# A change to a kernel

A Trainium2 kernel in raw Bass. Each change is traced through the code before it is run; then its result is given, and at the end why.

## The inputs

The reference program's inputs, by name, type and shape:

~~~text
x: float32 [1024, 512]
src: int32 [17408]
dst: int32 [17408]
L0_gnn_W: float32 [512, 512]
L0_gnn_b: float32 [512]
L0_gnn_diffusion_weights: float32 [4]
L0_ffn_Wg: float32 [512, 64]
L0_ffn_bg: float32 [64]
L0_ffn_W1: float32 [64, 512, 256]
L0_ffn_b1: float32 [64, 256]
L0_ffn_W2: float32 [64, 256, 512]
L0_ffn_b2: float32 [64, 512]
L0_ffn_gamma: float32 [512]
L0_ffn_beta: float32 [512]
L1_gnn_W1: float32 [512, 1024]
L1_gnn_att_src1: float32 [8, 128]
L1_gnn_att_dst1: float32 [8, 128]
L1_gnn_b1: float32 [1024]
L1_gnn_W2: float32 [1024, 512]
L1_gnn_att_src2: float32 [8, 64]
L1_gnn_att_dst2: float32 [8, 64]
L1_gnn_b2: float32 [512]
L1_ffn_Wr: float32 [512, 8]
L1_ffn_br: float32 [8]
L1_ffn_W1: float32 [8, 512, 256]
L1_ffn_b1: float32 [8, 256]
L1_ffn_W2: float32 [8, 256, 512]
L1_ffn_b2: float32 [8, 512]
~~~

## The kernel

This version passes the check below. Parts that the changes do not touch are left out, as marked.

~~~python
from contextlib import ExitStack
import concourse.bass as bass
from concourse import mybir
ALU = mybir.AluOpType
ACT = mybir.ActivationFunctionType
F32 = mybir.dt.float32
F32R = mybir.dt.float32r
BF16 = mybir.dt.bfloat16
F16 = mybir.dt.float16
I32 = mybir.dt.int32
U32 = mybir.dt.uint32
X = mybir.AxisListType.X
RMAX = bass.bass_isa.ReduceOp.max
P = 128
KIB = 1024
# ... lines 16 to 18 left out
def build(nc, ins, out):
    x_d, src_d, dst_d = ins["x"], ins["src"], ins["dst"]
    N, D = x_d.shape
    E = src_d.shape[0]
    NT = N // P
    KD = D // P
# ... lines 25 to 28 left out
    TOPK = 2
    HEADS, CH1 = ins["L1_gnn_att_src1"].shape
    CH2 = ins["L1_gnn_att_src2"].shape[1]
    F1 = HEADS * CH1
    KF = F1 // P
    EC = 4
    EP = EC * P
    EQ = E // EP
    assert E % EP == 0 and EQ <= P and N == 8 * P
    ctx = ExitStack()
    with ctx:
        used = []
        def sem(name):
            used.append(nc.alloc_semaphore(name))
            return used[-1]
# ... lines 44 to 49 left out
        def place(name, shape, dt, at):
            return nc.alloc_sbuf_tensor_at(name, shape, dt, offset=BASE + at)
# ... lines 52 to 54 left out
        PS = ctx.enter_context(nc.psum_tensor("PS", [P, 8, 512], F32))
        x = place("x_res", [P, NT, D], F32, 0)
        xln = place("xln", [P, NT, D], F32, 16 * KIB)
        xT = place("xT", [P, KD, N], F32, 32 * KIB)
# ... lines 59 to 61 left out
        ident = place("ident", [P, P], F32, 98 * KIB)
        onesb = place("onesb", [P, P], BF16, 98 * KIB + 512)
        before = place("before", [P, P], BF16, 98 * KIB + 768)
# ... lines 65 to 84 left out
        def bcast(v, n):
            return v.rearrange("(o n) -> o n", o=1).to_broadcast([P, n])
        def within(value, least, most):
            return nc.s_assert_within(value, least, most,
                                      skip_runtime_bounds_check_because="it follows from the loop's bounds")
# ... lines 90 to 96 stand in the diff
            with nc.Block() as block:
                @block.vector
                def _(dve):
                    n = [0]
                    def link(ins):
                        n[0] += 1
                        ins.then_inc(s_chain, 1)
                        dve.wait_ge(s_chain, n[0])
                    if loaded is not None:
                        dve.wait_ge(loaded, 16)
                    for t in range(NT):
                        last = dve.bn_stats(st[:, t, :], src[:, t, :])
                    link(last)
                    for t in range(NT):
                        last = dve.bn_aggr(mv[:, t, :], st[:, t, :])
# ... lines 112 to 119 left out
                    for t in range(NT):
                        dve.tensor_scalar(xln[:, t, :], src[:, t, :], mv[:, t, 0:1], rs[:, t:t + 1],
# ... lines 122 to 127 stand in the diff
                        act.wait_ge(s_turned, t + 1)
                        act.copy(xT[:, :, t * P:(t + 1) * P],
# ... lines 130 to 135 stand in the diff
                            pe.wait_ge(s_moved, t - 1)
                        for k in range(KD):
                            last = pe.transpose(PS[:, t % 2, k * P:(k + 1) * P], xln[:, t, k * P:(k + 1) * P],
                                                ident[:])
                        last.then_inc(s_turned, 1)
# ... lines 141 to 162 left out
        rows = place("rows", [1, 6, NT], F32, 206 * KIB + 256)
# ... lines 164 to 168 left out
        def by_tile(a, t):
            return a[:, :, t * P:(t + 1) * P]
# ... lines 171 to 176 left out
        s_chain, s_chp = sem("prep_chain"), sem("prep_chain_pool")
        s_stat, s_sqrt, s_rs, s_norm = (sem("ln0_" + k) for k in ("stat", "sqrt", "rs", "norm"))
        s_xt, s_xtm, s_h0, s_hi0, s_lo0 = (sem("h0_" + k) for k in ("turned", "moved", "sum", "hi", "lo"))
# ... lines 180 to 182 left out
            def _(sp):
                sp.dma_start(dstq[:], dst_d.rearrange("(q e) -> q e", e=EP)).then_inc(s_in_e, 16)
                sp.dma_start(srcq[:], src_d.rearrange("(q e) -> q e", e=EP)).then_inc(s_in_e, 16)
                sp.dma_start(x[:], x_d.rearrange("(t p) d -> p t d", p=P)).then_inc(s_in_x, 16)
                sp.dma_start(W0[:], ins["L0_gnn_W"].rearrange("(k p) n -> p k n", p=P)).then_inc(s_in_w, 16)
                sp.dma_start(b0[:], bcast(ins["L0_gnn_b"], D)).then_inc(s_in_w, 16)
                sp.dma_start(wdiff[:], bcast(ins["L0_gnn_diffusion_weights"], STEPS + 1)).then_inc(s_in_w, 16)
# ... lines 190 to 426 left out
        lo = [place("lo0", [P, NT, D], F32R, 128 * KIB), place("lo1", [P, NT, D], F32R, 32 * KIB)]
        acc = place("acc", [P, NT, D], F32, 176 * KIB)
        least1 = place("least1", [P, 2, N], F32, 192 * KIB)
        cur = place("cur", [P, 2, D], F32, 202 * KIB)
        phase()
# ... lines 432 to 440 stand in the diff
                    pool.tensor_scalar(least1[:, s % 2, :], CT[:, s, :], 1.0, None, ALU.max).then_inc(s_one, 1)
                    pool.tensor_scalar(CT[:, s, :], CT[:, s, :], 0.0, NEG, ALU.is_equal, ALU.mult
                                       ).then_inc(s_none, 1)
            @block.tensor
            def _(pe):
                for i in range(1, STEPS + 1):
# ... lines 447 to 449 left out
                    for t in range(NT):
# ... lines 451 to 459 left out
                        mm.then_inc(s_sum, 1)
            @block.scalar
            def _(act):
                for i in range(1, STEPS + 1):
                    for t in range(NT):
                        n = (i - 1) * NT + t
                        act.wait_ge(s_sum, n + 1)
# ... lines 467 to 513 left out
        def routing(name, X0, K, logits_w, bias_d, b2_d, flat, NB, xs, xln, xT, sb, prefetch, vectors=None):
            s_w, s_log, s_logm, s_exp, s_pick = (sem(f"{name}_{k}") for k in ("w", "logits", "moved", "exp", "pick"))
            s_rank, s_pos, s_jt, s_sc, s_behind = (sem(f"{name}_{k}") for k in ("rank", "pos", "jtab", "scattered", "behind"))
            s_chain, s_lead, s_gate = sem(name + "_chain"), sem(name + "_lead"), sem(name + "_gate")
# ... lines 518 to 521 left out
            sw, swT, cnt, nb, cum, beg = sb["sw"], sb["swT"], sb["cnt"], sb["nb"], sb["cum"], sb["beg"]
            first, more, off, offo, nbi = sb["first"], sb["more"], sb["off"], sb["offo"], sb["nbi"]
            G, MG, pos, posi = sb["G"], sb["MG"], sb["pos"], sb["posi"]
            jtab, c0, c1, own, owni, start, starti = (
                sb[k] for k in ("jtab", "c0", "c1", "own", "owni", "start", "starti"))
# ... lines 527 to 549 stand in the diff
                            pool.indirect_dma_start(xs, bass.IndirectOffsetOnAxis(posi[:, t, k:k + 1], 0),
                                                    xln[:, t, :], None).then_inc(s_sc, 16)
                    pool.wait_ge(s_sc, 16 * NT * K)
                @block.tensor
                def _(pe):
                    pe.wait_ge(s_w, 48)
                    for t in range(NT):
                        if t >= 2:
                            pe.wait_ge(s_logm, t - 1)
                        for k in range(KD):
                            mm = pe.matmul(PS[:, t % 2, 0:X0], xT[:, k, t * P:(t + 1) * P], wg[:, k, :],
# ... lines 561 to 568 stand in the diff
                        for j in range(min(t, NT)):
# ... lines 570 to 580 left out
                def _(act):
                    if K == 1:
                        act.wait_ge(s_lead, 1)
                        act.activation(sb["gate"][:], sm[:], ACT.Exp).then_inc(s_gate, 1)
                    for t in range(NT if K > 1 else 0):
                        act.wait_ge(s_ready, t + 1)
# ... lines 587 to 593 stand in the diff
                def _(dve):
                    n = [0]
                    def link(ins):
                        n[0] += 1
                        ins.then_inc(s_chain, 1)
                        dve.wait_ge(s_chain, n[0])
                    dve.wait_ge(s_w, 48)
# ... lines 601 to 634 left out
                    def summed(dst, src):
                        link(dve.tensor_tensor_scan(dst[:], src[:], src[:], 0.0, ALU.add, ALU.bypass))
# ... lines 637 to 675 left out
                        link(dve.tensor_copy(sb["rowsi"][:], beg[:]))
# ... lines 677 to 701 left out
        def router_buffers(tag, X0, K, NB, flat, at, scratch=None):
            NO = NB if flat else NB - X0
# ... lines 704 to 715 left out
            for group in (names, passing):
                if group is passing:
                    made["end"] = at
                    at = at if scratch is None else scratch[0]
                for k, (shape, dt) in group.items():
                    if k == "c0" and scratch is not None:
                        at = scratch[1]
# ... lines 723 to 732 left out
        r0 = router_buffers("r0", NX0, TOPK, NB0, False, 176 * KIB, (102 * KIB, 199 * KIB + 512))
        assert r0["end"] <= 199 * KIB + 512, r0["end"] / 1024
        WR = 8
        w1r = place("w1r", [P, WR, KD, H], F32, 112 * KIB)
        w2r = place("w2r", [P, WR, HC, D], F32, 144 * KIB)
        s_w0, s_w1 = ([lasting(f"x{n}_w{j}") for j in range(WR)] for n in (0, 1))
# ... lines 739 to 840 stand in the diff
        xgT = place("xgT", [P, 2, KD, P], F32, 42 * KIB)
        hT = place("hT", [P, 2, HC, P], F32, 110 * KIB)
        yo = place("yo", [P, 4, D], F32, 199 * KIB + 512)
# ... lines 844 to 853 left out
        def loop(eng, body):
            for j in range(WR):
                body(j, 0, j, False)
            with eng.Fori(1, NX0 // WR - 1) as g:
                for j in range(WR):
# ... lines 859 to 871 stand in the diff
                return slice(e, e + 1) if isinstance(e, int) else bass.ds(e, 1)
            with nc.Block() as block:
                @block.gpsimd
                def _(pool):
# ... lines 876 to 878 left out
                    LAG = 6
                    def fetch(e):
                        wait(pool, s_t, e - 3)
                        pool.indirect_dma_start(xg[:, e % 4, :], None, xs[0:rows, :], bass.IndirectOffsetOnAxis(
                            picked[:, e:e + 1], 0), bounds_check=rows - 1, oob_is_err=False).then_inc(s_xg[e % 4], 16)
                    def store(e):
                        pool.wait_ge(s_ym, e + 1)
                        pool.indirect_dma_start(ys[0:rows, :], bass.IndirectOffsetOnAxis(picked[:, e:e + 1], 0),
                                                yo[:, e % 4, :], None, bounds_check=rows - 1, oob_is_err=False
                                                ).then_inc(s_ys[e % 4], 16)
                    pool.wait_ge(s_clear, 1)
                    for e in range(blocks + LAG):
                        if e < blocks:
# ... lines 892 to 902 stand in the diff
                            sp.dma_start(xg[:, j % 4, :], xs[bass.ds(first_row(sp, table, e, rows), P), :]
                                         ).then_inc(s_xg[j % 4], 16)
                        ahead = e + WR // 2
                        if not isinstance(e, int):
                            ahead = within(sp.snap(ahead), 0, blocks - 1)
# ... lines 908 to 916 left out
                def _(pe):
                    pe.wait_ge(s_b1, 16)
# ... lines 919 to 921 left out
                    mm.then_inc(s_b1t, 1)
                    def turn(e, g, j):
                        pe.wait_ge(s_xg[j % 4], (g * (WR // 4) + j // 4 + 1) * 16)
# ... lines 925 to 954 left out
                def _(act):
# ... lines 956 to 977 left out
                    if picked is None:
                        store(blocks - 1, (blocks - 1) % 4)
                        act.wait_ge(s_ys[0], 16 * (blocks + 1))
                @block.vector
                def _(dve):
                    def turned(e, j):
                        dve.wait_ge(s_t, e + 1)
                        wait(dve, s_h, e - 1)
                        dve.tensor_copy(xgT[:, j % 2, :, :].rearrange("p k n -> p (k n)"), PS[:, j % 2, :]
                                        ).then_inc(s_tm, 1)
# ... lines 988 to 995 left out
                    def body(e, g, j, last):
                        if not last:
                            turned(e + 1, (j + 1) % 4)
                        if not (isinstance(e, int) and e == 0):
                            moved(e - 1, g * (WR // 4) + (j - 1) // 4, (j + 3) % 4)
                    loop(dve, body)
# ... lines 1002 to 1008 stand in the diff
        s_t, s_tm, s_h, s_hm, s_y, s_ym = (sem("x1_" + k) for k in ("t", "tm", "h", "hm", "y", "ym"))
        with nc.Block() as block:
# ... lines 1011 to 1017 left out
            def _(sp):
                def body(j):
# ... lines 1020 to 1022 left out
                    sp.dma_start(w1r[:, 0, :, :], ins["L0_ffn_W1"][bass.ds(e, 1)].rearrange(
                        "o (k p) h -> p (o k) h", p=P)).then_inc(s_w, 16)
                    sp.dma_start(w2r[:, 0, :, :], ins["L0_ffn_W2"][bass.ds(e, 1)].rearrange(
                        "o (k p) h -> p (o k) h", p=P)).then_inc(s_w, 16)
# ... lines 1027 to 1053 left out
            def _(act):
                def body(j):
                    e = act.value_load(owni[0:1, bass.ds(j, 1)], min_val=0, max_val=NX0 - 1)
                    act.wait_ge(s_h, j + 1)
                    for c in range(HC):
                        a = act.activation(hT[:, 0, c, :], PS[:, 2, c * P:(c + 1) * P], ACT.Relu,
                                           bias=b1T[:, c, bass.ds(e, 1)])
                    a.then_inc(s_hm, 1)
                each(act, body)
            @block.vector
            def _(dve):
                def body(j):
                    dve.wait_ge(s_t, j + 1)
                    dve.tensor_copy(xgT[:, 0, :, :].rearrange("p k n -> p (k n)"), PS[:, 0, :]).then_inc(s_tm, 1)
                    dve.wait_ge(s_y, j + 1)
                    dve.tensor_copy(yo[:, 0, :], PS[:, 4, :]).then_inc(s_ym, 1)
                each(dve, body)
# ... lines 1071 to 1077 stand in the diff
        W1t = [place("W1t0", [P, KD, FH1], F32, 161 * KIB), place("W1t1", [P, KD, FH1 // 2], F32, 169 * KIB),
               place("W1t2", [P, KD, FH1 // 2], F32, r0["M_at"])]
# ... lines 1080 to 1084 left out
        nmr2 = place("nmr2", [P, NT], F32, 97 * KIB + 448)
        st2 = place("st2", [P, NT, 6], F32, 97 * KIB + 480)
# ... lines 1087 to 1093 stand in the diff
        with nc.Block() as block:
# ... lines 1095 to 1101 stand in the diff
                sp.dma_start(W1t[2][:], W_d[:, :, FH1 + FH1 // 2:F1]).then_inc(s_w1t, 16)
            @block.gpsimd
            def _(pool):
                def gather(t):
                    if t >= 4:
                        pool.wait_ge(s_sum, t - 3)
# ... lines 1108 to 1138 stand in the diff
                        mm = pe.matmul(PS[:, 7, t * 2 * HEADS:(t + 1) * 2 * HEADS], xT[:, k, own], v1[:, k, :],
                                       start=(k == 0), stop=(k == KD - 1))
# ... lines 1141 to 1158 left out
            def _(act):
                def h_moved(t):
                    act.wait_ge(s_h, t + 1)
                    act.copy(h1[:, t, 0:HEADS // 2, 0:CH1],
                             PS[:, 4 + t % 2, :].rearrange("p (h c) -> p h c", c=CH1)).then_inc(s_hm, 1)
                    act.wait_ge(s_hq, t + 1)
                    q = slice(t % 2 * FH1 // 2, (t % 2 + 1) * FH1 // 2)
                    act.copy(h1[:, t, HEADS // 2:HEADS // 2 + 2, 0:CH1],
                             PS[:, 6, q].rearrange("p (h c) -> p h c", c=CH1)).then_inc(s_hqm, 1)
                def root(t):
# ... lines 1169 to 1187 stand in the diff
                def link(ins):
                    n[0] += 1
                    ins.then_inc(s_chain, 1)
                    dve.wait_ge(s_chain, n[0])
# ... lines 1192 to 1195 left out
                    link(dve.reciprocal(u, s))
                    link(dve.tensor_scalar(u, u, v, s, ALU.mult, ALU.add))
# ... lines 1198 to 1204 stand in the diff
                    dve.scalar_tensor_tensor(o, yb[:, t % 4, 1, :], top[:, t, 1:2], o, ALU.mult, ALU.add
                                             ).then_inc(s_sum, 1)
                    dve.wait_ge(s_sum, t + 1)
                    link(dve.bn_stats(st[:, t, :], o))
                    link(dve.bn_aggr(mv[:, t, :], st[:, t, :]))
                    dve.tensor_scalar(one(ve, t), mv[:, t, 1:2], LN_EPS, None, ALU.add).then_inc(s_stat, 1)
# ... lines 1211 to 1223 stand in the diff
                    dve.tensor_scalar(one(ve2, t), mv2[:, t, 1:2], LN_EPS, None, ALU.add).then_inc(s_stat2, 1)
                def scaled(t):
                    dve.wait_ge(s_sqrt2, t + 1)
                    rooted(one(ve2, t), one(sq2, t), one(tq2, t))
                    link(dve.tensor_scalar(one(tq2, t), one(tq2, t), 0.5, None, ALU.mult))
                    link(dve.reciprocal(one(rs2, t), one(tq2, t)))
                    dve.scalar_tensor_tensor(one(nmr2, t), mv2[:, t, 0:1], -1.0, one(rs2, t), ALU.mult, ALU.mult
# ... lines 1231 to 1242 stand in the diff
        as02 = place("as02", [P, NT, HEADS], F32, 97 * KIB + 256)
# ... lines 1244 to 1265 left out
        def attend(tag, KI, CH, xT, W, W_d, v, h, bias_d, adr, qdr, final):
            F = HEADS * CH
# ... lines 1268 to 1277 left out
            if final:
                UNITS = [[(t, 0, slice(0, FH), slice(0, FH))] for t in range(NT)] + quarters
                H0 = 6
                H_AT = (0, 1), (0, 3), (1, 1), (1, 5), (2, 1), (2, 5), (3, 5), (4, 1), (4, 5), (5, 1)
            else:
# ... lines 1283 to 1291 stand in the diff
                    if hd < HEADS - 2:
# ... lines 1293 to 1297 left out
            EARLY = 5
# ... lines 1299 to 1313 stand in the diff
                bias = place(tag + "_bias", [P, F], F32, 16 * KIB)
# ... lines 1315 to 1318 left out
            s_w = [sem(f"{tag}_w{j}") for j in range(2)]
# ... lines 1320 to 1327 left out
            s_bias, s_relu, s_sum, s_all, s_exp, s_O, s_ev, s_tr, s_xm, s_chain = (
                sem(f"{tag}_{k}") for k in ("bias", "relu", "sum", "scores", "exp", "O", "ev", "tr", "xm", "chain"))
            s_oT, s_z, s_ze, s_ln = (sem(f"{tag}_{k}") for k in ("oT", "z", "ze", "ln"))
            with nc.Block() as block:
                @block.sync
                def _(sp):
                    for half in range(2 if final else 0):
                        sp.dma_start(W[half][:], W_d.rearrange(
                            "(k p) n -> p k n", p=P)[:, :, half * FH:(half + 1) * FH]).then_inc(s_w[half], 16)
                    if not final:
                        with nc.allow_non_contiguous_dma(reason="one value per head and partition"):
                            sp.dma_start(b1T2[:], bias_d.rearrange("(h c) -> c h", c=CH)).then_inc(s_bias, 16)
# ... lines 1340 to 1475 left out
                def _(dve):
# ... lines 1477 to 1526 left out
                        maxed(1, t)
# ... lines 1528 to 1534 stand in the diff
                    normed(HEADS - 1)
                    if final:
                        dve.wait_ge(s_ev, HEADS * EVS)
                        dve.wait_ge(s_bias, 16)
# ... lines 1539 to 1547 left out
                        for t in range(NT):
                            last = dve.scalar_tensor_tensor(x[:, t, :], zo[:, t, :], ve[:, t:t + 1], x[:, t, :],
# ... lines 1550 to 1552 left out
                def _(pe):
# ... lines 1554 to 1613 left out
                    def rows(hd, moved):
# ... lines 1615 to 1621 left out
                    def turned(hd, half, moved):
                        pe.wait_ge(s_ev, EVS * (hd + 1))
                        wait(pe, s_xm, 2 * hd + half)
                        pe.wait_ge(s_hm, moved)
                        for d in range(NT // 2):
                            mm = pe.transpose(PS[:, 3, d * P:(d + 1) * P], o1[:, half * NT // 2 + d, :], ident[:])
                        mm.then_inc(s_tr, 1)
                    def q_row(hd):
                        pe.wait_ge(s_q, hd + 1)
                        pe.wait_ge(s_bm, 1)
                        for t in range(NT):
                            mm = pe.matmul(PS[:, 2 + t // 4, (t % 4) * P:(t % 4 + 1) * P],
                                           q4[:, hd % 2, t:t + 1].to_broadcast([P, P]), ident[:], start=True, stop=True)
                        mm.then_inc(s_q0, 1)
                    a_row(0)
                    if final:
                        pe.wait_ge(s_w[0], 16)
                    for i in range(H0):
# ... lines 1640 to 1647 stand in the diff
                    pe.wait_ge(s_q0m, 1)
                    pe.wait_ge(s_ones, 1)
                    turns = 0
                    for k in range(PAIRS):
# ... lines 1652 to 1655 left out
                        if (hd, s) in H_AFTER:
                            wait(pe, s_hm, H_AFTER[hd, s])
# ... lines 1658 to 1695 left out
        s_zb, s_bias, s_sum, s_add, s_out = [sem(f"f_zb{t}") for t in range(NT)], sem("f_bias"), sem("f_sum"), sem("f_add"), sem("f_out")
        with nc.Block() as block:
            @block.sync
            def _(sp):
                for t in range(NT):
                    sp.wait_ge(s_add, t + 1)
                    sp.dma_start(out[t * P:(t + 1) * P, :], x[:, t, :]).then_inc(s_out, 16)
                sp.wait_ge(s_out, 16 * NT)
            @block.gpsimd
            def _(pool):
                for t in range(NT):
                    pool.indirect_dma_start(zb[:, t, :], None, ys_dram[1][0:N, :],
                                            bass.IndirectOffsetOnAxis(r1["posi"][:, t, 0:1], 0)).then_inc(s_zb[t], 16)
            @block.tensor
            def _(pe):
                for t in range(NT):
                    pe.matmul(PS[:, t, :], r1["swT"][:, t * P:(t + 1) * P], r1["b2s"][:], start=True, stop=True
                              ).then_inc(s_bias, 1)
            @block.vector
            def _(dve):
                for t in range(NT):
                    dve.wait_ge(s_zb[t], 16)
                    dve.wait_ge(s_bias, t + 1)
                    dve.tensor_tensor(zb[:, t, :], zb[:, t, :], PS[:, t, :], ALU.add).then_inc(s_sum, 1)
                    dve.wait_ge(s_sum, t + 1)
                    dve.scalar_tensor_tensor(x[:, t, :], zb[:, t, :], r1["gate"][:, t:t + 1], x[:, t, :],
                                             ALU.mult, ALU.add).then_inc(s_add, 1)
# ... lines 1723 to 1740 left out
~~~

## The check

Each version is built for the chip and then run in the instruction-level simulator with its race detector on. The run must end, and the outputs must be finite and agree with the reference within bounds. A version can fail by a data race, a semaphore race, a deadlock, NaN or inf, wrong values, a read of memory that it has not written, or a refusal by the build. The simulator fills memory that was never written with NaN and refuses most reads of bytes that still belong to an earlier tile.

## Change 1, to the kernel above

~~~diff
--- before.py
+++ after.py
@@ -90,7 +90,7 @@
         def phase():
             if len(used) > 70:
                 recycle()
-        def layernorm(name, src, xln, xT, loaded=None):
+        def layernorm(name, src, xln, xT, loaded=None, vectors=None):
             s_stat, s_sqrt, s_tiles = sem(name + "_stat"), sem(name + "_sqrt"), sem(name + "_tiles")
             s_turned, s_moved = sem(name + "_turned"), sem(name + "_moved")
             s_chain = sem(name + "_chain")
@@ -122,6 +122,9 @@
                                           ALU.subtract, ALU.mult).then_inc(s_tiles, 1)
                 @block.scalar
                 def _(act):
+                    if vectors is not None:
+                        vectors.move_att(act)
+                        vectors.move(act, 0, 5)
                     act.wait_ge(s_stat, 1)
                     act.activation(sq[:], ve[:], ACT.Sqrt).then_inc(s_sqrt, 1)
                     for t in range(NT):
@@ -130,6 +133,9 @@
                                  PS[:, t % 2, :].rearrange("p (k n) -> p k n", k=KD)).then_inc(s_moved, 1)
                 @block.tensor
                 def _(pe):
+                    if vectors is not None:
+                        vectors.turn_att(pe)
+                        vectors.products(pe, 0, 5)
                     for t in range(NT):
                         pe.wait_ge(s_tiles, t + 1)
                         if t >= 2:
@@ -432,9 +438,101 @@
         s_sum, s_cur, s_hi, s_lo, s_acc = (sem("gnn_" + k) for k in ("sum", "cur", "hi", "lo", "acc"))
         s_chain = sem("gnn_chain")
         s_one, s_ln, s_none, s_log = (sem("gnn_" + k) for k in ("one", "ln", "none", "log"))
+        v1 = place("v1", [P, KD, 2 * HEADS], F32, 96 * KIB)
+        v2 = place("v2", [P, KF, 2 * HEADS], F32, 96 * KIB + 256)
+        class Vectors:
+            chunks = ([("L1_gnn_W1", k, c) for k in range(KD) for c in range(F1 // 512)] +
+                      [("L1_gnn_W2", k, 0) for k in range(KF)])
+            wc = place("wc", [P, len(chunks), 512], F32, 112 * KIB)
+            wct = place("wct", [P, 2, 512], F32, 172 * KIB)
+            att1 = place("att1", [2 * HEADS, CH1], F32, 96 * KIB + 768)
+            att2 = place("att2", [HEADS, 2 * CH2], F32, 97 * KIB + 256)
+            att1T = place("att1T", [P, 2 * HEADS], F32, 97 * KIB + 768)
+            att2T = place("att2T", [P, HEADS // 2, 4], F32, 97 * KIB + 832)
+            assert CH1 == P and 2 * CH2 == P and HEADS * CH2 == 512
+            def __init__(self):
+                self.s_att, self.s_attp, self.s_attm, self.s_zero = (
+                    sem("v_att"), sem("v_turned_att"), sem("v_moved_att"), sem("v_zero"))
+                self.s_wc, self.s_wt, self.s_wtm, self.s_v = (
+                    [sem(f"v_w{j}") for j in range(4)], sem("v_turned"), sem("v_moved"), sem("v_sum"))
+            def load(self, sp):
+                att1, att2 = self.att1, self.att2
+                sp.dma_start(att1[0:HEADS, :], ins["L1_gnn_att_src1"]).then_inc(self.s_att, 16)
+                sp.dma_start(att1[HEADS:2 * HEADS, :], ins["L1_gnn_att_dst1"]).then_inc(self.s_att, 16)
+                sp.dma_start(att2[0:HEADS // 2, :], ins["L1_gnn_att_src2"].rearrange("(b h) c -> b (h c)", h=2)
+                             ).then_inc(self.s_att, 16)
+                sp.dma_start(att2[HEADS // 2:HEADS, :], ins["L1_gnn_att_dst2"].rearrange("(b h) c -> b (h c)", h=2)
+                             ).then_inc(self.s_att, 16)
+                n = len(self.chunks) // 4
+                for j, w in enumerate(("L1_gnn_W1", "L1_gnn_W1", "L1_gnn_W2", "L1_gnn_W2")):
+                    half = ins[w].rearrange("(g k p) n -> g p k n", g=2, p=P)[j % 2]
+                    sp.dma_start(self.wc[:, n * j:n * (j + 1), :].rearrange(
+                        "p (k c) n -> p k (c n)", c=half.shape[2] // 512), half).then_inc(self.s_wc[j], 16)
+            def clear(self, pool):
+                pool.memset(self.att2T[:], 0.0).then_inc(self.s_zero, 1)
+            def turn_att(self, pe):
+                pe.wait_ge(self.s_att, 64)
+                pe.transpose(PS[:, 4, 0:2 * HEADS], self.att1[:], ident[0:2 * HEADS, 0:2 * HEADS])
+                pe.transpose(PS[:, 4, 2 * HEADS:3 * HEADS], self.att2[:], ident[0:HEADS, 0:HEADS]
+                             ).then_inc(self.s_attp, 1)
+            def turned(self, pe, i):
+                pe.wait_ge(self.s_wc[i // (len(self.chunks) // 4)], 16)
+                if i >= 2:
+                    pe.wait_ge(self.s_wtm, i - 1)
+                for b in range(4):
+                    mm = pe.transpose(PS[:, 5 + i % 2, b * P:(b + 1) * P], self.wc[:, i, b * P:(b + 1) * P], ident[:])
+                mm.then_inc(self.s_wt, 1)
+            def summed(self, pe, i):
+                name, k, c = self.chunks[i]
+                pe.wait_ge(self.s_wtm, i + 1)
+                for b in range(4):
+                    if name == "L1_gnn_W1":
+                        hd = 4 * c + b
+                        to = PS[:, 7, k * 2 * HEADS + hd:(k + 1) * 2 * HEADS:HEADS]
+                        by = self.att1T[:, hd:2 * HEADS:HEADS]
+                    else:
+                        at = (KD + k) * 2 * HEADS
+                        to = PS[:, 7, at:at + 2 * HEADS].rearrange("p (a h) -> p a h", a=2)[:, :, 2 * b:2 * b + 2]
+                        by = self.att2T[:, b, :]
+                    mm = pe.matmul(to, self.wct[:, i % 2, b * P:(b + 1) * P], by, start=True, stop=True)
+                mm.then_inc(self.s_v, 1)
+            def products(self, pe, first, last):
+                self.turned(pe, first)
+                pe.wait_ge(self.s_attm, 1)
+                for i in range(first, last):
+                    if i + 1 < last:
+                        self.turned(pe, i + 1)
+                    self.summed(pe, i)
+            def move_att(self, act):
+                act.wait_ge(self.s_attp, 1)
+                act.wait_ge(self.s_zero, 1)
+                act.copy(self.att1T[:], PS[:, 4, 0:2 * HEADS])
+                for a in range(2):
+                    for half in range(2):
+                        own = slice(half * CH2, (half + 1) * CH2)
+                        last = act.copy(self.att2T[own, :, 2 * a + half], PS[own, 4, 2 * HEADS + a * HEADS // 2:
+                                                                              2 * HEADS + (a + 1) * HEADS // 2])
+                last.then_inc(self.s_attm, 1)
+            def move(self, act, first, last):
+                for i in range(first, last):
+                    act.wait_ge(self.s_wt, i + 1)
+                    if i >= 2:
+                        act.wait_ge(self.s_v, i - 1)
+                    act.copy(self.wct[:, i % 2, :], PS[:, 5 + i % 2, :]).then_inc(self.s_wtm, 1)
+                if last < len(self.chunks):
+                    return
+                act.wait_ge(self.s_v, len(self.chunks))
+                act.copy(v1[:].rearrange("p k n -> p (k n)"), PS[:, 7, 0:KD * 2 * HEADS])
+                act.copy(v2[:].rearrange("p k n -> p (k n)"), PS[:, 7, KD * 2 * HEADS:(KD + KF) * 2 * HEADS])
+        vectors = Vectors()
         with nc.Block() as block:
+            @block.sync
+            def _(sp):
+                sp.wait_ge(s_sum, 2 * NT)
+                vectors.load(sp)
             @block.gpsimd
             def _(pool):
+                vectors.clear(pool)
                 for s in range(NT):
                     if s >= 2:
                         pool.wait_ge(s_log, s - 1)
@@ -527,23 +625,19 @@
             b2s = sb["b2s"]
             NO = NB if flat else NB - X0
             LOGP = P.bit_length() - 1
-            V_AHEAD = 5
+            V_FIRST, V_AHEAD = 5, 7
             with nc.Block() as block:
                 @block.sync
                 def _(sp):
                     sp.dma_start(wg[:], logits_w.rearrange("(k p) n -> p k n", p=P)).then_inc(s_w, 16)
                     sp.dma_start(bg[:], bcast(bias_d, X0)).then_inc(s_w, 16)
                     sp.dma_start(b2s[:], b2_d).then_inc(s_w, 16)
-                    if vectors is not None:
-                        vectors.load(sp)
+                    sp.dma_start(xs[N * K:N * K + P, :], xln[:, 0, :]).then_inc(s_behind, 16)
                     prefetch(sp)
-                    sp.dma_start(xs[N * K:N * K + P, :], xln[:, 0, :]).then_inc(s_behind, 16)
                     sp.wait_ge(s_behind, 16)
                 @block.gpsimd
                 def _(pool):
                     pool.iota(jtab[:], [[1, NO], [0, X0]], 0, 0, allow_small_or_imprecise_dtypes=True).then_inc(s_jt, 1)
-                    if vectors is not None:
-                        vectors.clear(pool)
                     pool.wait_ge(s_pos, 1)
                     for t in range(NT):
                         for k in range(K):
@@ -561,8 +655,7 @@
                                            start=(k == 0), stop=(k == KD - 1))
                         mm.then_inc(s_log, 1)
                     if vectors is not None:
-                        vectors.turn_att(pe)
-                        vectors.products(pe, 0, V_AHEAD)
+                        vectors.products(pe, V_FIRST, V_AHEAD)
                     pe.wait_ge(s_pick, 1)
                     for t in range(NT + 1):
                         o = PS[:, 2 + t // 8, (t % 8) * X0:(t % 8 + 1) * X0]
@@ -587,7 +680,7 @@
                         act.activation(lg[:, t, :], lg[:, t, :], ACT.Exp, bias=nm[:, t:t + 1],
                                        accum_out=sm[:, t:t + 1]).then_inc(s_exp, 1)
                     if vectors is not None:
-                        vectors.move(act)
+                        vectors.move(act, V_FIRST, len(vectors.chunks))
                     act.wait_ge(s_tw, 1)
                     act.copy(swT[:], PS[0:X0, 0:2, :].rearrange("p a n -> p (a n)")).then_inc(s_twm, 1)
                 @block.vector
@@ -739,102 +832,21 @@
         def load_weights(sp, W1_d, W2_d, one, j, s_w):
             sp.dma_start(w1r[:, j, :, :], W1_d[one].rearrange("o (k p) h -> p (o k) h", p=P)).then_inc(s_w[j], 16)
             sp.dma_start(w2r[:, j, :, :], W2_d[one].rearrange("o (k p) h -> p (o k) h", p=P)).then_inc(s_w[j], 16)
-        v1 = place("v1", [P, KD, 2 * HEADS], F32, 96 * KIB)
-        v2 = place("v2", [P, KF, 2 * HEADS], F32, 96 * KIB + 256)
-        class Vectors:
-            chunks = ([("L1_gnn_W1", k, c) for k in range(KD) for c in range(F1 // 512)] +
-                      [("L1_gnn_W2", k, 0) for k in range(KF)])
-            wc = place("wc", [P, len(chunks), 512], F32, 112 * KIB)
-            wct = place("wct", [P, 2, 512], F32, 32 * KIB)
-            att1 = place("att1", [2 * HEADS, CH1], F32, 96 * KIB + 768)
-            att2 = place("att2", [HEADS, 2 * CH2], F32, 97 * KIB + 256)
-            att1T = place("att1T", [P, 2 * HEADS], F32, 97 * KIB + 768)
-            att2T = place("att2T", [P, HEADS // 2, 4], F32, 97 * KIB + 832)
-            assert CH1 == P and 2 * CH2 == P and HEADS * CH2 == 512
-            def __init__(self):
-                self.s_att, self.s_attp, self.s_attm, self.s_zero = (
-                    sem("v_att"), sem("v_turned_att"), sem("v_moved_att"), sem("v_zero"))
-                self.s_wc, self.s_wt, self.s_wtm, self.s_v = (
-                    [sem(f"v_w{j}") for j in range(4)], sem("v_turned"), sem("v_moved"), sem("v_sum"))
-            def load(self, sp):
-                att1, att2 = self.att1, self.att2
-                sp.dma_start(att1[0:HEADS, :], ins["L1_gnn_att_src1"]).then_inc(self.s_att, 16)
-                sp.dma_start(att1[HEADS:2 * HEADS, :], ins["L1_gnn_att_dst1"]).then_inc(self.s_att, 16)
-                sp.dma_start(att2[0:HEADS // 2, :], ins["L1_gnn_att_src2"].rearrange("(b h) c -> b (h c)", h=2)
-                             ).then_inc(self.s_att, 16)
-                sp.dma_start(att2[HEADS // 2:HEADS, :], ins["L1_gnn_att_dst2"].rearrange("(b h) c -> b (h c)", h=2)
-                             ).then_inc(self.s_att, 16)
-                n = len(self.chunks) // 4
-                for j, w in enumerate(("L1_gnn_W1", "L1_gnn_W1", "L1_gnn_W2", "L1_gnn_W2")):
-                    half = ins[w].rearrange("(g k p) n -> g p k n", g=2, p=P)[j % 2]
-                    sp.dma_start(self.wc[:, n * j:n * (j + 1), :].rearrange(
-                        "p (k c) n -> p k (c n)", c=half.shape[2] // 512), half).then_inc(self.s_wc[j], 16)
-            def clear(self, pool):
-                pool.memset(self.att2T[:], 0.0).then_inc(self.s_zero, 1)
-            def turn_att(self, pe):
-                pe.wait_ge(self.s_att, 64)
-                pe.transpose(PS[:, 4, 0:2 * HEADS], self.att1[:], ident[0:2 * HEADS, 0:2 * HEADS])
-                pe.transpose(PS[:, 4, 2 * HEADS:3 * HEADS], self.att2[:], ident[0:HEADS, 0:HEADS]
-                             ).then_inc(self.s_attp, 1)
-            def turned(self, pe, i):
-                pe.wait_ge(self.s_wc[i // (len(self.chunks) // 4)], 16)
-                if i >= 2:
-                    pe.wait_ge(self.s_wtm, i - 1)
-                for b in range(4):
-                    mm = pe.transpose(PS[:, 5 + i % 2, b * P:(b + 1) * P], self.wc[:, i, b * P:(b + 1) * P], ident[:])
-                mm.then_inc(self.s_wt, 1)
-            def summed(self, pe, i):
-                name, k, c = self.chunks[i]
-                pe.wait_ge(self.s_wtm, i + 1)
-                for b in range(4):
-                    if name == "L1_gnn_W1":
-                        hd = 4 * c + b
-                        to = PS[:, 7, k * 2 * HEADS + hd:(k + 1) * 2 * HEADS:HEADS]
-                        by = self.att1T[:, hd:2 * HEADS:HEADS]
-                    else:
-                        at = (KD + k) * 2 * HEADS
-                        to = PS[:, 7, at:at + 2 * HEADS].rearrange("p (a h) -> p a h", a=2)[:, :, 2 * b:2 * b + 2]
-                        by = self.att2T[:, b, :]
-                    mm = pe.matmul(to, self.wct[:, i % 2, b * P:(b + 1) * P], by, start=True, stop=True)
-                mm.then_inc(self.s_v, 1)
-            def products(self, pe, first, last):
-                if first == 0:
-                    self.turned(pe, 0)
-                    pe.wait_ge(self.s_attm, 1)
-                for i in range(first, last):
-                    if i + 1 < len(self.chunks):
-                        self.turned(pe, i + 1)
-                    self.summed(pe, i)
-            def move(self, act):
-                act.wait_ge(self.s_attp, 1)
-                act.wait_ge(self.s_zero, 1)
-                act.copy(self.att1T[:], PS[:, 4, 0:2 * HEADS])
-                for a in range(2):
-                    for half in range(2):
-                        own = slice(half * CH2, (half + 1) * CH2)
-                        last = act.copy(self.att2T[own, :, 2 * a + half], PS[own, 4, 2 * HEADS + a * HEADS // 2:
-                                                                              2 * HEADS + (a + 1) * HEADS // 2])
-                last.then_inc(self.s_attm, 1)
-                for i in range(len(self.chunks)):
-                    act.wait_ge(self.s_wt, i + 1)
-                    if i >= 2:
-                        act.wait_ge(self.s_v, i - 1)
-                    act.copy(self.wct[:, i % 2, :], PS[:, 5 + i % 2, :]).then_inc(self.s_wtm, 1)
-                act.wait_ge(self.s_v, len(self.chunks))
-                act.copy(v1[:].rearrange("p k n -> p (k n)"), PS[:, 7, 0:KD * 2 * HEADS])
-                act.copy(v2[:].rearrange("p k n -> p (k n)"), PS[:, 7, KD * 2 * HEADS:(KD + KF) * 2 * HEADS])
         def first_experts(sp):
-            for e in range(WR):
+            def second(e):
                 sp.dma_start(w2r[:, e, :, :], ins["L0_ffn_W2"][e:e + 1].rearrange("o (k p) h -> p (o k) h", p=P)
                              ).then_inc(s_w0[e], 16)
+            for e in range(WR - 1):
+                second(e)
             for e in range(WR):
                 sp.wait_ge(vectors.s_wt, 2 * e + 2)
                 sp.dma_start(w1r[:, e, :, :], ins["L0_ffn_W1"][e:e + 1].rearrange("o (k p) h -> p (o k) h", p=P)
                              ).then_inc(s_w0[e], 16)
+            sp.wait_ge(vectors.s_v, len(vectors.chunks))
+            second(WR - 1)
         phase()
-        layernorm("ln1", x, xln, xT)
+        layernorm("ln1", x, xln, xT, None, vectors)
         phase()
-        vectors = Vectors()
         routing("rt0", NX0, TOPK, ins["L0_ffn_Wg"], ins["L0_ffn_bg"], ins["L0_ffn_b2"], False, NB0,
                 xs_dram[0], xln, xT, r0, first_experts, vectors)
         xg = place("xg", [P, 4, D], F32, 102 * KIB)
@@ -859,13 +871,17 @@
                     body(eng.snap(g * WR + j), g, j, False)
             for j in range(WR):
                 body(NX0 - WR + j, NX0 // WR - 1, j, j == WR - 1)
-        def experts(tag, blocks, table, W1_d, W2_d, b1_d, xs, ys, rows, loop, s_w, fetched, owner=None, picked=None):
+        v1 = place("v1", [P, KD, 2 * HEADS], F32, 96 * KIB)
+        v2 = place("v2", [P, KF, 2 * HEADS], F32, 96 * KIB + 256)
+        beta = place("beta", [P, D], F32, 32 * KIB)
+        def experts(tag, blocks, table, W1_d, W2_d, b1_d, xs, ys, rows, loop, s_w, fetched, owner=None, picked=None,
+                    beta_d=None):
             NX = b1_d.shape[0]
             s_clear = sem(tag + "_clear")
             s_xg = [sem(f"{tag}_xg{j}") for j in range(4)]
             s_ys = [sem(f"{tag}_ys{j}") for j in range(1 if picked is None else 4)]
             s_t, s_tm, s_h, s_hm, s_y, s_ym = (sem(tag + "_" + k) for k in ("t", "tm", "h", "hm", "y", "ym"))
-            s_b1, s_b1t, s_b1m = (sem(tag + "_" + k) for k in ("b1", "b1t", "b1m"))
+            s_b1, s_b1t, s_b1m, s_beta = (sem(tag + "_" + k) for k in ("b1", "b1t", "b1m", "beta"))
             def expert(eng, e):
                 if owner is not None:
                     return bass.ds(first_row(eng, owner, e, NX - 1), 1)
@@ -892,11 +908,17 @@
                             fetch(e)
                         if e >= LAG:
                             store(e - LAG)
+                        if beta_d is not None and 2 * LAG <= e < 2 * LAG + NT:
+                            t = e - 2 * LAG
+                            pool.wait_ge(s_beta, 16)
+                            pool.tensor_tensor(x[:, t, :], x[:, t, :], beta[:], ALU.add)
                     for j in range(4):
                         pool.wait_ge(s_ys[j], 16 * (blocks // 4))
                 @block.sync
                 def _(sp):
                     sp.dma_start(b1s[0:NX, :], b1_d).then_inc(s_b1, 16)
+                    if beta_d is not None:
+                        sp.dma_start(beta[:], bcast(beta_d, D)).then_inc(s_beta, 16)
                     def body(e, g, j, last):
                         wait(sp, s_y, e - 3)
                         if picked is None:
@@ -1002,7 +1024,7 @@
                     moved(blocks - 1, (blocks - 1) // 4, (blocks - 1) % 4)
         phase()
         experts("x0", NX0, None, ins["L0_ffn_W1"], ins["L0_ffn_W2"], ins["L0_ffn_b1"], xs_dram[0], ys_dram[0],
-                N * TOPK, loop, s_w0, True, None, r0["rowsi"])
+                N * TOPK, loop, s_w0, True, None, r0["rowsi"], ins["L0_ffn_beta"])
         NO0 = NB0 - NX0
         phase()
         s_next, s_w, s_xg, s_ys = (sem("x1_" + k) for k in ("next", "w", "xg", "ys"))
@@ -1071,7 +1093,6 @@
         yb = place("yb", [P, 4, TOPK, D], F32, 145 * KIB)
         o0 = place("o0", [P, 4, D], F32, 102 * KIB)
         gamma = place("gamma", [P, D], F32, 199 * KIB + 512)
-        beta = place("beta", [P, D], F32, 201 * KIB + 512)
         h1 = place("h1", [P, NT, HEADS, CH1 + 1], F32, 112 * KIB)
         ab = place("ab", [P, NT, 2 * HEADS], F32, 96 * KIB + 768)
         FH1 = F1 // 2
@@ -1087,7 +1108,7 @@
         assert 97 * KIB + 480 + 4 * NT * 6 <= 98 * KIB
         phase()
         s_yb, s_gb, s_w1t = [sem(f"c0_yb{j}") for j in range(4)], sem("c0_gb"), sem("c0_w")
-        s_bias, s_o, s_sum, s_beta, s_chain = (sem("c0_" + k) for k in ("bias", "o", "sum", "beta", "chain"))
+        s_bias, s_o, s_sum, s_chain = (sem("c0_" + k) for k in ("bias", "o", "sum", "chain"))
         s_stat, s_sqrt, s_stat2, s_sqrt2, s_rs2 = (sem("c0_" + k) for k in ("stat", "sqrt", "stat2", "sqrt2", "rs2"))
         s_free, s_xln, s_xt, s_xtm = (sem("c0_" + k) for k in ("free", "xln", "turned", "moved"))
         s_ab, s_h, s_hq, s_hm, s_hqm = (sem("c0_" + k) for k in ("ab", "h", "hq", "hm", "hqm"))
@@ -1095,7 +1116,6 @@
             @block.sync
             def _(sp):
                 sp.dma_start(gamma[:], bcast(ins["L0_ffn_gamma"], D)).then_inc(s_gb, 16)
-                sp.dma_start(beta[:], bcast(ins["L0_ffn_beta"], D)).then_inc(s_gb, 16)
                 W_d = ins["L1_gnn_W1"].rearrange("(k p) n -> p k n", p=P)
                 sp.dma_start(W1t[0][:], W_d[:, :, 0:FH1]).then_inc(s_w1t, 16)
                 sp.dma_start(W1t[1][:], W_d[:, :, FH1:FH1 + FH1 // 2]).then_inc(s_w1t, 16)
@@ -1108,31 +1128,26 @@
                     for k in range(TOPK):
                         pool.indirect_dma_start(yb[:, t % 4, k, :], None, ys_dram[0][0:N * TOPK, :], bass.IndirectOffsetOnAxis(
                             r0["posi"][:, t, k:k + 1], 0)).then_inc(s_yb[t % 4], 16)
-                for t in range(4):
+                for t in range(NT):
                     gather(t)
-                pool.wait_ge(s_gb, 32)
-                for t in range(NT):
-                    pool.tensor_tensor(x[:, t, :], x[:, t, :], beta[:], ALU.add).then_inc(s_beta, 1)
-                    if t + 4 < NT:
-                        gather(t + 4)
             @block.tensor
             def _(pe):
                 def bias(t):
-                    if t >= 2:
-                        pe.wait_ge(s_o, t - 1)
-                    pe.matmul(PS[:, t % 2, :], r0["swT"][:, t * P:(t + 1) * P], r0["b2s"][:], start=True,
+                    if t >= 3:
+                        pe.wait_ge(s_o, t - 2)
+                    pe.matmul(PS[:, t % 3, :], r0["swT"][:, t * P:(t + 1) * P], r0["b2s"][:], start=True,
                               stop=True).then_inc(s_bias, 1)
-                bias(0)
-                bias(1)
+                for t in range(3):
+                    bias(t)
                 for t in range(NT):
-                    if t + 2 < NT:
-                        bias(t + 2)
                     pe.wait_ge(s_xln, t + 1)
-                    if t >= 2:
-                        pe.wait_ge(s_xtm, t - 1)
+                    if t:
+                        pe.wait_ge(s_xtm, t)
                     for k in range(KD):
-                        mm = pe.transpose(PS[:, 2 + t % 2, k * P:(k + 1) * P], xln[:, t, k * P:(k + 1) * P], ident[:])
+                        mm = pe.transpose(PS[:, 3, k * P:(k + 1) * P], xln[:, t, k * P:(k + 1) * P], ident[:])
                     mm.then_inc(s_xt, 1)
+                    if t + 3 < NT:
+                        bias(t + 3)
                     pe.wait_ge(s_xtm, t + 1)
                     own = slice(t * P, (t + 1) * P)
                     for k in range(KD):
@@ -1169,19 +1184,18 @@
                     act.wait_ge(s_stat, t + 1)
                     act.activation(sq[:, t:t + 1], ve[:, t:t + 1], ACT.Sqrt).then_inc(s_sqrt, 1)
                 root(0)
-                root(1)
                 for t in range(NT):
                     act.wait_ge(s_stat2, t + 1)
                     act.activation(sq2[:, t:t + 1], ve2[:, t:t + 1], ACT.Sqrt).then_inc(s_sqrt2, 1)
-                    if t + 2 < NT:
-                        root(t + 2)
+                    if t + 1 < NT:
+                        root(t + 1)
                     act.wait_ge(s_rs2, t + 1)
                     act.activation(xln[:, t, :], x[:, t, :], ACT.Identity, bias=nmr2[:, t:t + 1],
                                    scale=rs2[:, t:t + 1]).then_inc(s_xln, 1)
                     if t:
                         h_moved(t - 1)
                     act.wait_ge(s_xt, t + 1)
-                    act.copy(by_tile(xT, t), PS[:, 2 + t % 2, :].rearrange("p (k n) -> p k n", k=KD)).then_inc(s_xtm, 1)
+                    act.copy(by_tile(xT, t), PS[:, 3, :].rearrange("p (k n) -> p k n", k=KD)).then_inc(s_xtm, 1)
             @block.vector
             def _(dve):
                 n = [0]
@@ -1198,7 +1212,7 @@
                 def summed(t):
                     o = o0[:, t % 4, :]
                     dve.wait_ge(s_bias, t + 1)
-                    dve.tensor_tensor(o, PS[:, t % 2, :], xln[:, t, :], ALU.add).then_inc(s_o, 1)
+                    dve.tensor_tensor(o, PS[:, t % 3, :], xln[:, t, :], ALU.add).then_inc(s_o, 1)
                     dve.wait_ge(s_o, t + 1)
                     dve.wait_ge(s_yb[t % 4], 32 * (t // 4 + 1))
                     link(dve.scalar_tensor_tensor(o, yb[:, t % 4, 0, :], top[:, t, 0:1], o, ALU.mult, ALU.add))
@@ -1211,13 +1225,12 @@
                 def added(t):
                     o = o0[:, t % 4, :]
                     if t == 0:
-                        dve.wait_ge(s_gb, 32)
+                        dve.wait_ge(s_gb, 16)
                     link(dve.scalar_tensor_tensor(o, o, mv[:, t, 0:1], gamma[:], ALU.subtract, ALU.mult))
                     dve.wait_ge(s_sqrt, t + 1)
                     rooted(one(ve, t), one(sq, t), one(tq, t))
                     link(dve.tensor_scalar(one(tq, t), one(tq, t), 0.5, None, ALU.mult))
                     link(dve.reciprocal(one(rs, t), one(tq, t)))
-                    dve.wait_ge(s_beta, t + 1)
                     link(dve.scalar_tensor_tensor(x[:, t, :], o, one(rs, t), x[:, t, :], ALU.mult, ALU.add))
                     link(dve.bn_stats(st2[:, t, :], x[:, t, :]))
                     link(dve.bn_aggr(mv2[:, t, :], st2[:, t, :]))
@@ -1231,12 +1244,10 @@
                                              ).then_inc(s_rs2, 1)
                 summed(0)
                 for t in range(NT):
+                    added(t)
                     if t + 1 < NT:
                         summed(t + 1)
-                    if t:
-                        scaled(t - 1)
-                    added(t)
-                scaled(NT - 1)
+                    scaled(t)
                 dve.wait_ge(s_ab, NT)
                 dve.tensor_copy(ab[:].rearrange("p t h -> p (t h)"), PS[:, 7, 0:NT * 2 * HEADS])
         x2T = place("x2T", [P, KF, N], F32, 16 * KIB)
@@ -1283,9 +1294,10 @@
                 UNITS = [[(NT - 1, 0, slice(0, FH), slice(0, FH))], [(NT - 1, 1, slice(0, FQ), slice(0, FQ))],
                          *([(t, 2, slice(0, FQ), out) for t, _, _, out in unit] for unit in quarters[NT // 2:])]
                 H0 = 2
-                H_AT = (0, 1), (0, 4), (1, 4), (2, 4)
+                H_AT = (0, 1), (0, 5), (1, 1), (2, 1)
             H_AFTER = dict(zip(H_AT, range(H0, len(UNITS))))
-            H_MOVED = {(hd + (s + 3) // NT, (s + 3) % NT): i for (hd, s), i in H_AFTER.items()}
+            LATE = 3 if final else 2
+            H_MOVED = {(hd + (s + LATE) // NT, (s + LATE) % NT): i for (hd, s), i in H_AFTER.items()}
             assert H0 + len(H_AT) == len(UNITS)
             def h_units(hd, s):
                 if not final:
@@ -1299,15 +1311,15 @@
             FIRST = {0: ((1, 5),), 1: ((1, 6),), 2: ((1, 7),), 3: ((2, 0), (2, 1)), 4: ((2, 2), (2, 3)),
                      5: ((2, 4), (2, 5)), 6: ((2, 6), (2, 7)), 7: ((3, 0),)}
             LATER = ({0: (1,), 1: (2,), 2: (3,), 3: (4,), 5: (5, 6), 6: (7,)} if final else
-                     {1: (1,), 2: (2,), 3: (3,), 4: (4, 5), 5: (6,), 6: (7,)})
+                     {0: (1,), 2: (2,), 3: (3,), 4: (4, 5), 5: (6,), 6: (7,)})
             def maxima(hd, s):
                 if hd == 0:
                     return FIRST[s]
                 if s == NT - 1:
                     return ((hd + 3, 0),) if hd + 3 < HEADS else ()
                 return tuple((hd + 2, t) for t in LATER.get(s, ())) if hd + 2 < HEADS else ()
-            A_ROW = {1: 2, **{8 * (hd - 3) + 5: hd for hd in range(3, HEADS)}}
-            Q_AFTER = {4: 1, 7: 2, **{NT * (hd - 1): hd for hd in range(3, HEADS)}}
+            A_ROW = {1: 2, **{8 * (hd - 3) + 6: hd for hd in range(3, HEADS)}}
+            Q_AFTER = {4: 1, 7: 2, **{NT * (hd - 1) + 2: hd for hd in range(3, HEADS)}}
             def h_before(hd, s):
                 return H0 + sum(at < (hd, s) for at in H_AFTER)
             if final:
@@ -1528,7 +1540,7 @@
                     for k in range(PAIRS):
                         hd, s = k // NT, k % NT
                         counted(k)
-                        if hd and s == (4 if final else 0):
+                        if hd and s == (4 if final else 1):
                             normed(hd - 1)
                         for ahead, t in maxima(hd, s):
                             maxed(ahead, t)
@@ -1640,8 +1652,8 @@
                         wait(pe, s_hm, i - 1)
                         h_tile(i, i % 2)
                         if i == (H0 - 3 if final else H0 - 1):
+                            q_row(0)
                             a_row(1)
-                            q_row(0)
                     if final:
                         pe.wait_ge(s_w[1], 16)
                     pe.wait_ge(s_hm, H0)
~~~

### Trace

1. Hunks in order.
- `layernorm` gains `vectors`: ACT runs `move_att`, `move(0, 5)`; PE runs `turn_att`, `products(0, 5)` (banks 4 to 7).
- `v1`, `v2` and class `Vectors` move before the gnn block. `wct` goes from 32 KiB to 172 KiB, `move` now takes a range, and `vectors = Vectors()` allocates its semaphores there. SP loads after `s_sum >= 2 * NT`; Pool clears `att2T`.
- `routing`: `V_FIRST, V_AHEAD = 5, 7`; load and clear removed; the `xs` tail DMA goes before `prefetch`; `products(5, 7)`, `move(5, 16)`.
- `first_experts`: `w2r` slot 7 is loaded last, after `s_v`.
- `layernorm("ln1", ..., vectors)`.
- `v1`, `v2` are placed a second time; `beta` is placed at 32 KiB; new semaphore `s_beta`; Pool adds `beta` to `x` in `experts`.
- c0 block: beta load and add removed, bias banks `t % 3`, transposes into bank 3, ACT and DVE orders changed.
- `attend`: `H_AT`, `LATE`, `LATER`, `A_ROW`, `Q_AFTER`, `normed` position, `q_row(0)` before `a_row(1)`.

2. Sizes. `2 * CH2 == P` and `HEADS * CH2 == 512` give HEADS = 8, CH1 = 128, F1 = 1024, KF = 8. `x` spans 16 KiB over NT = 8 tiles, so D = 512 and KD = 4. Chunks: 4·2 + 8 = 16, so `wc` covers 112 to 144 KiB and `wct` 172 to 176 KiB. `w2r` starts at 144 KiB; with `w1r` at 4 KiB a slot, slot 7 of `w2r` is 172 to 176 KiB, the bytes of `wct`.

3. Does the load of `wc` hit live data in the gnn block? `lo0` sits at 128 KiB for 16 KiB, the upper half of `wc`. `lo1` is at 32 KiB. The load waits for `s_sum >= 16`, meaning PE has finished steps i = 1 and 2. Whether step 3 or a writer touches `lo[0]` afterwards depends on STEPS and on lines 447 to 513, which are left out. The same holds for the contents of 96 to 98 KiB and 112 to 128 KiB. The printed lines show no conflicting access.

4. Do the `Vectors` semaphores survive? `sem` appends each one to `used`, and `phase()` runs `recycle()` when `len(used) > 70`. Previously `Vectors()` came after both `phase()` calls. Now its 11 semaphores live across two `phase()` calls, and the `phase()` before `Vectors` counts without them. The code has a separate `lasting` allocator for such cases, and `Vectors` does not use it. If `recycle` fires, the counts restart: `s_wc` waits would hang, or stale handles would alias new semaphores. The count since the last recycle cannot be formed, because allocations in lines 141 to 426 and `recycle` itself are left out. The gnn block adds 10 + 11, and ln1 adds 6. This is a risk without a printed proof.

5. ln1 vectors by hand. PE: `turn_att` (`s_att >= 64`), `turned(0)`, wait `s_attm >= 1`, `turned(1)`, `summed(0)` (needs `s_wtm >= 1`), `turned(2)` (needs `s_wtm >= 1`, bank 5 freed by copy 0), `summed(1)`, ..., `turned(4)`, `summed(3)`, `summed(4)`. This ends with `s_wt = 5`, `s_v = 5`. ACT copy i needs `s_wt >= i + 1` and `s_v >= i - 1`; copy 2 overwrites `wct` slot 0 after `summed(0)`, copy 4 after `summed(2)`. No cycle: every wait is met by earlier work of the other engine. `move` returns early as 5 < 16. Banks 0 and 1 of the layernorm are disjoint from 4 to 7. ACT reads bank 5 or 6 while PE writes the other one or 7.

6. Routing. `products(5, 7)`: `turned(5)` writes bank 6, waits `s_wtm >= 4`, met. Then `turned(6)`, `summed(5)`, `summed(6)`. The later call is in left-out lines, evidently from `V_AHEAD`. The new `products` begins with `turned(first)` and the earlier call stops at `i + 1 < last`, so chunk 7 is turned exactly once. ACT reaches `move(5, 16)` after the `Exp` loop, which needs only `s_ready`. PE waits `s_pick` after needing copies 5 and 6 from ACT, which follow the exps, so there is no cycle. Copies 7 onward precede `act.wait_ge(s_tw, 1)`; their relation to PE's later order is in left-out lines. Bank 7 keeps chunks 0 to 4 from ln1. Each matmul has `start=True`; the Trainium skill, PSUM — Partial Sum Buffer, states that this clears written-bits and leaves data, so the earlier columns stay readable. Printed routing code uses banks 0 to 3 besides.

7. `first_experts`. Slots 0 to 6 of `w2r` end at 172 KiB. `w1r` slot e overwrites `wc` chunks 2e and 2e+1 after `s_wt >= 2e + 2`. Slot 7 of `w2r` waits `s_v >= 16`, the last PE read of `wct`, which itself followed ACT's last write through `s_wtm >= 16`. Each `s_w0[e]` still receives 32. The `xs` DMA is still awaited by `s_behind`.

8. Second `place("v1", ...)` and `place("v2", ...)`. `Vectors.move` reads `v1` from the enclosing scope when it is called. That call occurs in `routing("rt0")`, before the rebinding, so the writes go to the first tensors. The c0 block's `v1[:, k, :]` then names the second tensor, at the same offset 96 KiB and with the same name string. Under that second handle no instruction writes before PE's matmul reads it. If the allocator keys on name, this is either a refusal or the same tensor; if it makes a new tensor, the read is of bytes that belong to an earlier one, which the simulator refuses. The Trainium skill does not say how a repeated name is treated. By the printed lines, the reader's object has no writer.

9. `beta`. It spans 32 to 34 KiB, loaded at the start of `experts`; `xgT` starts at 42 KiB. `xT` is not read in the printed expert code. Pool adds for e = 12 to 19, inside `blocks + LAG` since NX0 // WR − 1 > 1 gives at least 24. Each tile is distinct, after `s_beta >= 16`. The adds carry no increment; the reader is in a later block. The removed `s_beta` and `s_gb` waits match, with `s_gb` now 16.

10. c0 order. DVE: `summed(0)`, `added(0)`, `summed(1)`, `scaled(0)`. ACT: `root(0)`, sqrt2(0), `root(1)` (needs `summed(1)`, which needs `s_bias >= 2`, `s_yb[1]`), then `s_rs2 >= 1`. Consistent. `bias(3)` reuses bank 0 after `s_o >= 1`; `bias(7)` bank 1 after `s_o >= 5`. Bank 3 transposes wait `s_xtm >= t`. `xln[:, t]` is overwritten after `s_rs2`, later than `summed(t)`. `gather(4)` waits `s_sum >= 1`; `gather(7)` waits 4. The step closes cleanly.

11. `attend`. `H_AT` keeps four entries; `H_MOVED` for non-final is (0,3), (0,7), (1,3), (2,3). `LATER` still covers tiles 1 to 7. `A_ROW` keys 1, 6, 14, ... do not collide; `Q_AFTER` keys 4, 7, 18, ... neither. These also alter the final pass. The consumers are left out, so deadlock or race there cannot be traced.

12. Weighing. The retimed handshakes that are printed close. The one printed defect is step 8: `v1` and `v2` are rebound after being written, so c0 reads a tensor that nothing wrote under that handle, on every schedule. A duplicate-name refusal at build would come earlier, but rests on unshown builder behaviour. Steps 3, 4 and 11 are possible only. The forecast is a refused read of another tensor's bytes at the `v1` matmul.

Verdict before the run: it reads memory that it has not written, or goes out of bounds (chance of passing: 22 in 100).

### Result

The version read memory that it had not written, or went out of bounds.

~~~text
RuntimeError: Attempt to read data for sbuf tensor v1_4319 (id: 116) accessed memory that's potentially conflicting with
  - v1_2688 (line 51, 
~~~

## Trying a fix

Step 8 found it: v1_4319 is the second `place("v1", ...)`, which the c0 matmul reads, and v1_2688 is the first, which `move` wrote. `v2` repeats the slip. The message is cut after line 51. One placement of each must serve writer and readers.

~~~diff
--- before.py
+++ after.py
@@ -872,6 +872,4 @@
             for j in range(WR):
                 body(NX0 - WR + j, NX0 // WR - 1, j, j == WR - 1)
-        v1 = place("v1", [P, KD, 2 * HEADS], F32, 96 * KIB)
-        v2 = place("v2", [P, KF, 2 * HEADS], F32, 96 * KIB + 256)
         beta = place("beta", [P, D], F32, 32 * KIB)
         def experts(tag, blocks, table, W1_d, W2_d, b1_d, xs, ys, rows, loop, s_w, fetched, owner=None, picked=None,
~~~

With the second pair gone, `v1` and `v2` still name the tensors that `Vectors.move` filled, so the c0 matmul and the later reads of `v2` find their own bytes. No address, wait or count changes. The remaining risk is a second fault in the c0 block or in the retimed `attend`, whose consumers are left out and which the first run probably never reached. A pass is the more likely outcome. Chance of passing: 82 in 100.

The patched version passed the check.

The run confirms that both repeated placements can go and that no second fault stops the check; the patched version was not run on a chip. The patch only quiets the check: offsets, shapes and instructions stay as they were. It gives up no part of the reordering. "which the c0 matmul reads" is likely, since the message names no instruction, and "the later reads of `v2`" rest on left-out lines.

## Why change 1 failed

The rule comes from the check and the message: most reads of bytes that still belong to an earlier tensor are refused, the `v1` matmul's among them, and a repeated name in `place` makes a separate tensor. In the kernel before the change each of the two was placed once, so writer and reader held the same tensor.

Both placements share offset, shape and dtype, so on a chip the read would address the bytes that `move` wrote; by the code only the checker objects (not run).

The trace in hindsight. Step 8 decided it, and it holds. Recounting confirms 16 chunks, `wc` at 112 to 144 KiB, and slot 7 of `w2r` on `wct` at 172 to 176 KiB. The message settles the doubt of step 8: the repeated name builds, as a new tensor. Steps 3, 4 and 11 rested on left-out lines, step 6 guessed the later `products` call, and step 9 assumed `NX0 // WR - 1 > 1`, which no printed line states. The patched version keeps the `wc` overlap with `lo0`, the semaphores held across `phase()` and the `attend` tables; none failed the check there, which settles nothing about the chip.

To carry over. When buffer declarations are moved earlier in a kernel that places tensors at fixed offsets, search for a second `place` over the same bytes, under the same name or another, and confirm that the writer and each reader hold the same tensor at the time their instructions are emitted.
